# A change to a kernel

A Trainium2 kernel in raw Bass. Each change is traced through the code before it is run; then its result is given, and at the end why.

## The inputs

From the reference program:

~~~python
kernel_name = 'mk_adj_preln_d2_adj_r2_c1e627'
_drawn_inputs = setup_inputs
def setup_inputs(seed: int=0):
    np.random.seed(seed)
    _w = jnp.asarray
    def _rec_inputs():
        import jax
        import jax.numpy as jnp
        _gk = jax.random.key(seed)
        x = -0.000929 + 1 * jax.random.normal(jax.random.fold_in(_gk, 1), (8192, 128), jnp.float32)
        _w = (1.0 + jnp.arange(8192, dtype=jnp.float32)) ** (-0.5)
        _w = _w / _w.mean()
        _pij = jnp.clip(0.000244141 * _w[:, None] * _w[None, :], 0.0, 1.0)
        _a = jax.random.uniform(jax.random.fold_in(_gk, 2), (8192, 8192)) < _pij
        adj = _a.astype(jnp.int32)
        return (x, adj)
    x, adj = _rec_inputs()
    def _L0_gnn_setup():
        import jax, jax.numpy as jnp
        import numpy as np
        NEG_INF = -1000000000.0
        key = jax.random.key(seed)
        k1, k2, k3, k4 = jax.random.split(key, 4)
        N, Fin, Fout = (4096, 128, 128)
        h = jax.random.normal(k1, (N, Fin), dtype=jnp.float32)
        adj = jax.random.randint(k2, (N, N), 0, 2, dtype=jnp.int32)
        W = jax.random.normal(k3, (Fin, Fout), dtype=jnp.float32) * (1.0 / np.sqrt(Fin))
        a = jax.random.normal(k4, (2 * Fout,), dtype=jnp.float32) * (1.0 / np.sqrt(2 * Fout))
        return {'h': h, 'adj': adj, 'W': W, 'a': a}
    _L0_gnn_all = _L0_gnn_setup()
    _L0_gnn_in = {k: v for k, v in _L0_gnn_all.items() if k in ('W', 'a')}
    del _L0_gnn_all
    def _L1_gnn_setup():
        import jax, jax.numpy as jnp
        import numpy as np
        N = 4096
        D_IN = 128
        D_OUT = 128
        ALPHA = 0.2
        NEG = -9000000000000000.0
        key = jax.random.key(seed)
        k1, k2, k3, k4 = jax.random.split(key, 4)
        input = jax.random.normal(k1, (N, D_IN), dtype=jnp.float32)
        adj = jax.random.randint(k2, (N, N), 0, 2, dtype=jnp.int32)
        lim_w = 1.414 * np.sqrt(6.0 / (D_IN + D_OUT))
        W = jax.random.uniform(k3, (D_IN, D_OUT), jnp.float32, -lim_w, lim_w)
        lim_a = 1.414 * np.sqrt(6.0 / (2 * D_OUT + 1))
        a = jax.random.uniform(k4, (2 * D_OUT, 1), jnp.float32, -lim_a, lim_a)
        return {'input': input, 'adj': adj, 'W': W, 'a': a}
    _L1_gnn_all = _L1_gnn_setup()
    _L1_gnn_in = {k: v for k, v in _L1_gnn_all.items() if k in ('W', 'a')}
    del _L1_gnn_all
    return {'x': x, 'adj': adj, 'L0_gnn_W': _L0_gnn_in['W'], 'L0_gnn_a': _L0_gnn_in['a'], 'L1_gnn_W': _L1_gnn_in['W'], 'L1_gnn_a': _L1_gnn_in['a']}
def setup_inputs(seed=0):
    import zlib
    import numpy as np
    out = dict(_drawn_inputs(seed))
    spreads = {}
    factors = {}
    for name, (base, spread) in spreads.items():
        noise = np.random.default_rng([zlib.crc32(name.encode()), seed]).standard_normal(out[name].shape)
        drawn = base * np.exp(spread * noise) if base else spread * noise
        out[name] = jnp.asarray(drawn.astype(out[name].dtype))
    for name, factor in factors.items():
        out[name] = (out[name] * factor).astype(out[name].dtype)
    return out
~~~

## The kernel

This version passes the check below. Parts that the changes do not touch are left out, as marked.

~~~python
from contextlib import ExitStack
import numpy as np
import concourse.bass as bass
from concourse import mybir
from concourse.alu_op_type import AluOpType as ALU
ACT = mybir.ActivationFunctionType
AX = mybir.AxisListType
F32 = mybir.dt.float32
BF16 = mybir.dt.bfloat16
I32 = mybir.dt.int32
U16 = mybir.dt.uint16
P = 128
WORD = 16
NW = P // WORD
FIND = 8
DEAL = 4
WIDE, SLIM = 4, 2
RING = 4
CH = 4
EPS = 1e-5
ALPHA = 0.2
MASKED = -1e30
FLOOR = -1e28
BLOCK_CODE = 1 << WORD
CONSTANTS = 7
class Chain:
    def __init__(self, eng, sem):
        self.eng, self.sem, self.n = eng, sem, 0
    def done(self, ins):
        ins.then_inc(self.sem, 1)
        self.n += 1
    def wait(self):
        self.eng.wait_ge(self.sem, self.n)
    def link(self, ins):
        self.done(ins)
        self.wait()
    def restart(self):
        if self.n:
            self.wait()
            self.eng.sem_clear(self.sem)
            self.n = 0
def gat_two_layers(nc, x, adj, W0, a0, W1, a1, ident_c, code_c, bitmask_c, block_c, lane_c, iota_c, before_c, out):
    N, F = x.shape
    T = N // P
    T2 = T // 2
    NC2 = T // CH // 2
    LD = 4
    LW = N // LD
    LB = LW // P
    VW = F + 3
    QC, KC, ONE = F, F + 1, F + 2
    VS = VW + 1
    NP = T // 2
    WP = min(10, NP)
    SL = max(-(-T // g) * g for g in (WIDE, SLIM, DEAL))
    PW = NW + 1
    NG = -(-T // SLIM)
    table = nc.dram_tensor("value_table", [N, VS], F32, kind="Internal").ap()
    x1 = nc.dram_tensor("x_between_layers", [N, F], F32, kind="Internal").ap()
    layer_in, layer_out = [x, x1], [x1, out]
    with ExitStack() as ctx:
        def sb(name, shape, dt=F32):
            return ctx.enter_context(nc.sbuf_tensor(name, shape, dt))
        def sem(name):
            return ctx.enter_context(nc.semaphore(name))
        def sem2(name):
            return [sem(f"{name}{i}") for i in range(2)]
        ident = sb("ident", [P, P])
        ones = sb("ones", [P, P])
        code_f = sb("code_f", [P, NW])
        code = sb("code", [P, NW], BF16)
        bitmask = sb("bitmask", [P, P], U16)
        blockcode = sb("blockcode", [P, T])
# ... lines 74 to 78 left out
        WT = sb("WT", [P, P])
# ... lines 80 to 83 left out
        vrow = sb("vrow", [P, 2, CH, VS])
        vsum = sb("vsum", [P, CH, VS])
        qcol = sb("qcol", [P, T])
        sumrep = sb("sumrep", [P, VS])
        gathered = sb("gathered", [P, max(RING * 2 * WIDE * VS, (LD + 1) * LW)])
        rows = gathered[:, 0:RING * 2 * WIDE * VS].rearrange("p (r t s w) -> p r t s w", r=RING, t=2, s=WIDE)
        adj_in = gathered[:, 0:LD * LW].bitcast(I32).rearrange("p (k n) -> p k n", k=LD)
        a01 = gathered[:, LD * LW:(LD + 1) * LW].bitcast(BF16).rearrange("p (k n) -> p k n", k=2)
        occ = sb("occ", [P, T])
        occ01 = sb("occ01", [P, T])
        base = sb("base", [P, T])
        cnt = sb("cnt", [P, 2])
        codes = sb("codes", [P, NW, T])
        top = sb("top", [P, NW, FIND])
        topi = sb("topi", [P, NW, FIND], I32)
        rank = sb("rank", [P, 1])
        unused = sb("unused", [P, FIND])
        place = sb("place", [P, FIND], I32)
        to_lane = sb("to_lane", [P, FIND], I32)
        less_lane = sb("less_lane", [P, FIND])
        to_slot = sb("to_slot", [P, FIND], I32)
        at_slot = sb("at_slot", [P, FIND, DEAL])
        item = sb("item", [P, FIND, PW])
        items = sb("items", [P, FIND, DEAL, PW])
        lane_dist = sb("lane_dist", [P, FIND, P])
# ... lines 109 to 111 left out
        nmax = sb("nmax", [1, 1])
        words = sb("words", [P, T, SL, NW], U16)
        idx = sb("idx", [P, T, SL], U16)
        nfind = sb("nfind", [1, T], I32)
        nslots = sb("nslots", [1, T], I32)
        npair = sb("npair", [1, NP], I32)
# ... lines 118 to 140 left out
        ps = ctx.enter_context(nc.psum_tensor("ps", [P, 8, 512], F32))
        kT = [ps[:, b, 0:2 * P].rearrange("p (t i) -> p t i", t=2) for b in range(2)]
        mrep = [ps[:, b, 2 * P:4 * P].rearrange("p (t i) -> p t i", t=2) for b in range(2)]
        qrep = [ps[:, 2 + b, 0:2 * P].rearrange("p (t i) -> p t i", t=2) for b in range(2)]
        prod = [ps[:, 4 + b, :].rearrange("p (t w) -> p t w", t=2)[:, :, 0:VW] for b in range(2)]
        s_const, s_memset, s_W, s_init = sem("s_const"), sem("s_memset"), sem("s_W"), sem("s_init")
        s_wt, s_wts, s_wa, s_was = sem("s_wt"), sem("s_wts"), sem("s_wa"), sem("s_was")
        s_var, s_std = sem2("s_var"), sem2("s_std")
        s_xin, s_h, s_hT, s_hTs = sem2("s_xin"), sem2("s_h"), sem2("s_hT"), sem2("s_hTs")
        s_wh, s_vrow, s_q, s_vs, s_tab = sem2("s_wh"), sem2("s_vrow"), sem2("s_q"), sem2("s_vs"), sem2("s_tab")
        s_sum, s_sumrep = sem("s_sum"), sem("s_sumrep")
        s_adj = [sem(f"s_adj{i}") for i in range(LD)]
        s_conv = [sem(f"s_conv{i}") for i in range(LD)]
        s_pack, s_code, s_cnt, s_cntT = sem2("s_pack"), sem2("s_code"), sem2("s_cnt"), sem2("s_cntT")
        s_place, s_dist, s_lane, s_items, s_dealt = sem("s_place"), sem("s_dist"), sem("s_lane"), sem("s_items"), sem("s_dealt")
        s_slots, s_packed = sem("s_slots"), sem("s_packed")
        s_idx, s_rows, s_zq = [[sem(f"{n}{r}") for r in range(RING)] for n in ("s_idx", "s_rows", "s_zq")]
        s_kr, s_kT, s_mb, s_mrep = [[sem(f"{n}{r}") for r in range(RING)] for n in ("s_kr", "s_kT", "s_mb", "s_mrep")]
        s_d, s_p, s_pv, s_fall, s_corr = [[sem(f"{n}{r}") for r in range(RING)] for n in ("s_d", "s_p", "s_pv", "s_fall", "s_corr")]
        s_qb, s_qrep, s_hmin, s_em, s_fin = sem("s_qb"), sem("s_qrep"), sem("s_hmin"), sem("s_em"), sem("s_fin")
        s_xres, s_out = sem2("s_xres"), sem2("s_out")
        s_held = sem("s_held")
        s_vchain, s_gchain = sem("s_vchain"), sem("s_gchain")
        def each_pair(eng, body):
            def straight(pairs):
                for p in pairs:
                    body(p, p % RING, p % 2, WIDE if p < WP else SLIM)
            def loop(first, last, width):
                if last > first:
                    with eng.Fori(0, (last - first) // RING) as j:
                        for i in range(RING):
                            p = first + i
                            body(j * RING + p, p % RING, p % 2, width)
# ... lines 174 to 179 left out
        def half(p):
            return p // 2
        def registers(eng, name, start):
            regs = [eng.alloc_register(f"{name}{r}") for r in range(RING)]
            for r in regs:
                eng.reg_mov(r, start)
            return regs
        def chunk(dram, c):
            return dram[bass.ds(c * (CH * P), CH * P), :].rearrange("(q p) f -> p q f", p=P)
        def credit(eng, *sems):
            for s in sems:
                eng.sem_inc(s, 1)
        def hold(eng, s, value):
            eng.wait_ge(s, value)
            eng.sem_inc(s_held, 1)
        block = ctx.enter_context(nc.Block())
        @block.sync
        def _(sp):
# ... lines 198 to 204 left out
            def load_x(layer):
                with sp.Fori(0, NC2) as cc:
                    for b in range(2):
                        sp.wait_ge(s_h[b], layer * NC2 + cc + 1)
                        sp.dma_start(xin[:, b], chunk(layer_in[layer], 2 * cc + b)).then_inc(s_xin[b], 16)
                        if b == 1:
                            store_values(layer, cc)
            def store_values(layer, cc):
                for b in range(2):
                    sp.wait_ge(s_vrow[b], layer * NC2 + cc + 2)
                    sp.dma_start(chunk(table, 2 * cc + b), vrow[:, b]).then_inc(s_tab[b], 16)
            def load_adj():
                with sp.Fori(0, T2) as tt:
                    for b in range(2):
                        t = 2 * tt + b
                        for k in range(LD):
                            sp.wait_ge(s_conv[k], t + 1)
                            sp.dma_start(adj_in[:, k], adj[bass.ds(t * P, P), k * LW:(k + 1) * LW]).then_inc(s_adj[k], 16)
            def pair_rows(dram, p):
                return dram[bass.ds(p * (2 * P), 2 * P), :].rearrange("(t i) f -> i t f", t=2)
            def residual_and_store(layer):
                def store(p, b):
                    sp.wait_ge(s_fin, layer * NP + p + 3)
                    sp.dma_start(pair_rows(layer_out[layer], p), obuf[:, b]).then_inc(s_out[b], 16)
                def body(p, r, b, G):
                    sp.wait_ge(s_fin, layer * NP + p + 1)
                    sp.dma_start(xres[:, b], pair_rows(layer_in[layer], p)).then_inc(s_xres[b], 16)
                    if isinstance(p, int) and p == 0:
                        return
                    store(p - 1, 1 - b)
# ... lines 235 to 244 left out
        def _(pool):
            chain = Chain(pool, s_gchain)
            unit = registers(pool, "pool_unit", 1)
            def sum_values(layer):
                chain.link(pool.memset(vsum[:, :, :], 0.0))
                chain.restart()
                with pool.Fori(0, NC2) as cc:
                    for b in range(2):
                        pool.wait_ge(s_vrow[b], layer * NC2 + cc + 2)
                        ins = pool.tensor_tensor(vsum[:, :, 0:VW], vsum[:, :, 0:VW], vrow[:, b, :, 0:VW], ALU.add)
                        chain.link(ins)
                        pool.sem_inc(s_vs[b], 1)
                    chain.restart()
            def gather(layer):
                for b in range(2):
                    pool.wait_ge(s_tab[b], 16 * NC2 * (layer + 1))
                def gather_group(p, r, g, G):
                    u = pool.snap(unit[r])
                    hold(pool, s_pv[r], u)
                    pool.tensor_copy(idxs[:, r, :, 0:G], idx[:, bass.ds(2 * p, 2), bass.ds(g * G, G)]).then_inc(s_idx[r], 1)
                    n = [pool.value_load(nslots[0:1, bass.ds(2 * p + i, 1)], min_val=1, max_val=T) for i in range(2)]
                    hold(pool, s_idx[r], u)
# ... lines 267 to 274 left out
                def body(p, r, b, G):
                    n = pool.value_load(npair[0:1, bass.ds(p, 1)], min_val=1, max_val=T)
                    with pool.Fori(0, (n + G - 1) // G) as g:
                        gather_group(p, r, g, G)
# ... lines 279 to 289 left out
        def _(act):
            unit = registers(act, "act_unit", 1)
            landed = registers(act, "act_landed", 0)
            def project(layer):
                with act.Fori(0, NC2) as cc:
                    c = layer * NC2 + cc
                    for b in range(2):
                        act.wait_ge(s_var[b], c + 1)
                        act.activation(stat[:, 2, :], stat[:, 2, :], ACT.Sqrt).then_inc(s_std[b], 1)
                        act.wait_ge(s_hT[b], c + 2)
                        act.activation(hT[:, b, :], ps[:, b, :], ACT.Copy).then_inc(s_hTs[b], 1)
                        with act.If(c > 0):
                            hold(act, s_tab[b], 16 * c)
                        act.wait_ge(s_wh[b], c + 1)
                        act.wait_ge(s_vs[b], c + 1)
                        act.wait_ge(s_q[b], c + 1)
                        wh = ps[:, 2 + 2 * b:4 + 2 * b, :].rearrange("p k (h w) -> p (k h) w", h=2)
                        act.activation(vrow[:, b, :, 0:F + 2], wh[:, :, 0:F + 2], ACT.Copy).then_inc(s_vrow[b], 1)
                        act.wait_ge(s_vrow[b], c + 2)
                        act.activation(qcol[:, bass.ds((2 * cc + b) * CH, CH)], vrow[:, b, :, QC], ACT.Copy).then_inc(s_q[b], 1)
            def attend(layer):
                def score(p, r, b, g, G):
                    more = act.value_load(ngather[0:1, bass.ds(g, 1), bass.ds(p, 1)], min_val=0, max_val=32 * G)
                    act.reg_add(landed[r], landed[r], more)
                    act.wait_ge(s_rows[r], act.snap(landed[r]))
                    for i in range(2):
                        for s in range(G):
                            ins = act.activation(sc[:, b, i, s, :], qrep[b][:, i, :], ACT.Identity,
                                                 bias=rows[:, r, i, s, KC:KC + 1])
                    ins.then_inc(s_zq[r], 1)
                def spread_query(p, b):
                    act.activation(qb[:, b], qcol[:, bass.ds(2 * p, 2)][:, :, None].to_broadcast([P, 2, P]),
                                   ACT.Copy).then_inc(s_qb, 1)
                def exponentials(r, b, G):
                    u = act.snap(unit[r])
                    act.wait_ge(s_d[r], u)
                    act.activation(pr[:, b, :, 0:G], sc[:, b, :, 0:G], ACT.Exp).then_inc(s_p[r], 1)
                    act.sem_inc(s_corr[r], 1)
                    act.reg_add(unit[r], unit[r], 1)
                def later_groups(p, r, b, n, G):
                    with act.Fori(1, (n + G - 1) // G) as g:
                        score(p, r, b, g, G)
                        u = act.snap(unit[r])
                        act.wait_ge(s_fall[r], u)
                        act.activation(corr[:, b], m_fall[:, b], ACT.Exp).then_inc(s_corr[r], 1)
                        act.wait_ge(s_d[r], u)
                        act.wait_ge(s_pv[r], u)
                        act.activation(pr[:, b, :, 0:G], sc[:, b, :, 0:G], ACT.Exp).then_inc(s_p[r], 1)
                        act.reg_add(unit[r], unit[r], 1)
                def first_score(p, r, b, G):
                    act.wait_ge(s_qrep, layer * NP + p + 1)
                    score(p, r, b, 0, G)
                    if not (isinstance(p, int) and p == NP - 1):
                        spread_query(p + 1, 1 - b)
                def elu_exponential(p, b):
                    act.wait_ge(s_hmin, layer * NP + p + 1)
                    act.activation(hmin[:, b], hmin[:, b], ACT.Exp).then_inc(s_em, 1)
                def body(p, r, b, G):
                    if isinstance(p, int) and p == 0:
                        spread_query(0, 0)
                        first_score(p, r, b, G)
                        return
                    r1, b1 = (r - 1) % RING, 1 - b
                    G1 = WIDE if isinstance(p, int) and p == WP else G
                    if T <= G1:
                        first_score(p, r, b, G)
                        exponentials(r1, b1, G1)
                        elu_exponential(p - 1, b1)
                        return
                    n = act.value_load(npair[0:1, bass.ds(p - 1, 1)], min_val=1, max_val=T)
                    with act.If(n > G1):
                        exponentials(r1, b1, G1)
# ... lines 362 to 370 left out
                if T > G:
                    n = act.value_load(npair[0:1, NP - 1:NP], min_val=1, max_val=T)
                    with act.If(n > G):
                        later_groups(NP - 1, r, b, n, G)
                elu_exponential(NP - 1, b)
            def pack():
                turn = act.alloc_register("act_turn")
                act.reg_mov(turn, 1)
                def lanes():
                    u = act.snap(turn)
                    act.wait_ge(s_place, u)
                    for s in range(FIND):
                        ins = act.activation(lane_dist[:, s, :], iota[:, :], ACT.Abs, bias=less_lane[:, s:s + 1])
                    ins.then_inc(s_dist, 1)
                    act.wait_ge(s_dist, u)
                    act.activation(at_lane[:, :, :], lane_dist[:, :, :], ACT.Relu, bias=1.0, scale=-1.0).then_inc(s_lane, 1)
                    act.reg_add(turn, turn, 1)
                with act.Fori(0, T) as t:
                    lanes()
                    n = act.value_load(nfind[0:1, bass.ds(t, 1)], min_val=1, max_val=T)
                    if T > FIND:
                        with act.If(n > FIND):
                            with act.Fori(1, (n + FIND - 1) // FIND):
                                lanes()
            credit(act, *s_hTs, *s_vrow, *s_q)
            project(0)
            pack()
            act.wait_ge(s_packed, 1)
            attend(0)
            project(1)
            attend(1)
        @block.vector
        def _(dve):
            chain = Chain(dve, s_vchain)
            unit = registers(dve, "dve_unit", 1)
            def init():
                dve.memset(ones[:, :], 1.0).then_inc(s_memset, 1)
                chain.done(dve.memset(vrow[:, :, :, VW - 1:VS], 1.0))
                chain.done(dve.memset(acc[:, :, :, :], 0.0))
                dve.wait_ge(s_const, 16 * CONSTANTS)
                chain.link(dve.tensor_copy(code[:, :], code_f[:, :]))
# ... lines 412 to 420 left out
            def layernorm(layer):
                with dve.Fori(0, NC2) as cc:
                    c = layer * NC2 + cc
                    for b in range(2):
# ... lines 425 to 437 left out
                        dve.scalar_tensor_tensor(hrow[:, b], cen[:, :, :], 0.0, stat[:, 3, :, None].to_broadcast([P, CH, F]),
                                                 ALU.max, ALU.mult).then_inc(s_h[b], 1)
                    chain.restart()
            def value_sums(layer):
                dve.wait_ge(s_sum, layer + 1)
                dve.tensor_copy(sumrep[:, 0:VW], ps[:, 7, 0:VW]).then_inc(s_sumrep, 1)
                dve.wait_ge(s_sumrep, layer + 1)
            deal = registers(dve, "dve_deal", 1)[0]
            def places(b):
                chain.link(dve.tensor_scalar(unused[:, :], iota[:, 0:FIND], cnt[:, b:b + 1], float(T * P), ALU.is_ge, ALU.mult))
                chain.link(dve.scalar_tensor_tensor(place[:, :], iota[:, 0:FIND], rank[:, 0:1], unused[:, :], ALU.add, ALU.add))
                chain.done(dve.tensor_scalar(to_lane[:, :], place[:, :], P - 1, None, ALU.bitwise_and))
                chain.done(dve.tensor_scalar(to_slot[:, :], place[:, :], P.bit_length() - 1, None, ALU.logical_shift_right))
                chain.wait()
                chain.link(dve.tensor_scalar(less_lane[:, :], to_lane[:, :], -1.0, None, ALU.mult))
                dve.sem_inc(s_place, 1)
            def find():
                for w in range(NW):
                    chain.done(dve.max(top[:, w, :], codes[:, w, :]))
                chain.wait()
                chain.link(dve.tensor_copy(topi[:, :, :], top[:, :, :]))
                parts = topi[:, :, :].bitcast(U16).rearrange("p w (s h) -> p s w h", h=2)
                chain.done(dve.tensor_copy(item[:, :, 0:NW], parts[:, :, :, 0]))
                chain.done(dve.tensor_scalar(item[:, :, NW], parts[:, :, 0, 1], float(P), lane[:, 0:1], ALU.mult, ALU.add))
            def send_items():
                chain.link(dve.tensor_tensor(at_slot[:, :, :], to_slot[:, :, None].to_broadcast([P, FIND, DEAL]),
                                             iota[:, None, 0:DEAL].to_broadcast([P, FIND, DEAL]), ALU.is_equal))
                dve.tensor_tensor(items[:, :, :, :], item[:, :, None, :].to_broadcast([P, FIND, DEAL, PW]),
                                  at_slot[:, :, :, None].to_broadcast([P, FIND, DEAL, PW]), ALU.mult).then_inc(s_items, 1)
            def take_dealt():
                hold(dve, s_dealt, dve.snap(deal))
                dve.reg_add(deal, deal, 1)
            def dealt_at(e):
                return dealt[:, bass.ds(e * DEAL, DEAL), :]
            dealt_ps = ps[:, 4, 0:DEAL * PW].rearrange("p (s w) -> p s w", s=DEAL)
            def keep_dealt(t, e):
                chain.done(dve.tensor_scalar(words[:, bass.ds(t, 1), bass.ds(e * DEAL, DEAL), :].rearrange("p t s w -> p (t s) w"),
                                             dealt_at(e)[:, :, 0:NW], -1.0, float(2 ** WORD - 1), ALU.mult, ALU.add))
                chain.done(dve.tensor_copy(idx[:, bass.ds(t, 1), bass.ds(e * DEAL, DEAL)].rearrange("p t s -> p (t s)"),
                                           dealt_at(e)[:, :, NW]))
            def next_deal():
                chain.link(dve.tensor_scalar(to_slot[:, :], to_slot[:, :], -float(DEAL), None, ALU.add))
            def further_deals(t, b):
                n = dve.value_load(load[0:1, bass.ds(t, 1)], min_val=0, max_val=2 * T)
                chain.restart()
                with dve.If(n > FIND):
                    rounds = (dve.value_load(nfind[0:1, bass.ds(t, 1)], min_val=1, max_val=T) + FIND - 1) // FIND
                    deals = (dve.value_load(nslots[0:1, bass.ds(t, 1)], min_val=1, max_val=T) + DEAL - 1) // DEAL
                    with dve.If(deals > 1):
                        with dve.Fori(1, deals) as e:
                            next_deal()
                            send_items()
                            take_dealt()
                            chain.link(dve.tensor_copy(dealt_at(e), dealt_ps))
                            chain.restart()
                    if T > FIND:
                        with dve.If(rounds > 1):
                            with dve.Fori(1, rounds):
                                for w in range(NW):
                                    chain.done(dve.match_replace(codes[:, w, :], top[:, w, :], codes[:, w, :], 0.0))
                                chain.done(dve.tensor_scalar(cnt[:, b:b + 1], cnt[:, b:b + 1], -float(FIND), None, ALU.add))
                                chain.done(dve.tensor_scalar(rank[:, :], rank[:, :], float(FIND), None, ALU.add))
                                chain.wait()
                                places(b)
                                find()
                                chain.restart()
                                with dve.Fori(0, deals) as e:
                                    send_items()
                                    take_dealt()
                                    chain.done(dve.tensor_tensor(dealt_at(e), dealt_at(e), dealt_ps, ALU.add))
                                    next_deal()
                                    chain.restart()
                    with dve.If(deals > 1):
                        with dve.Fori(1, deals) as e:
                            keep_dealt(t, e)
                            chain.restart()
            def pack():
                def convert(t, k):
                    dve.wait_ge(s_adj[k], 16 * (t + 1))
                    dve.wait_ge(s_pack[k % 2], 2 * t + k // 2 + 1)
                    dve.tensor_scalar(a01[:, k % 2, :], adj_in[:, k, :], 0.0, None, ALU.is_gt).then_inc(s_conv[k], 1)
                def count_slots(t, b):
                    pc = ps[:, 2 + b, :]
                    dve.wait_ge(s_cntT[b], half(t) + 1)
                    chain.done(dve.tensor_reduce(nmax[:, :], pc[0:1, 0:P], AX.X, ALU.max))
                    chain.done(dve.tensor_scalar(total[:, 0:1], pc[0:1, P + 1:P + 2], float(P - 1), None, ALU.add))
                    chain.done(dve.tensor_copy(rank[:, :], pc[:, P:P + 1]))
                    chain.wait()
                    chain.done(dve.tensor_scalar(nfind[0:1, bass.ds(t, 1)], nmax[:, :], 1.0, None, ALU.max))
                    chain.link(dve.tensor_scalar(total[:, 1:2], total[:, 0:1], P.bit_length() - 1, None, ALU.logical_shift_right))
                    chain.link(dve.tensor_scalar(nslots[0:1, bass.ds(t, 1)], total[:, 1:2], 1.0, None, ALU.max))
                    chain.done(dve.scalar_tensor_tensor(load[0:1, bass.ds(t, 1)], total[:, 1:2], float(FIND / DEAL), nmax[:, :],
                                                        ALU.mult, ALU.max))
                def keep_slots(t, b):
                    take_dealt()
                    chain.link(dve.tensor_copy(dealt_at(0), dealt_ps))
                    if T > min(FIND, DEAL):
                        further_deals(t, b)
                    keep_dealt(t, 0)
                def body(t, b, before, after):
                    pk = ps[:, 1 - b, 0:T * NW]
                    if after:
                        convert(t, 0)
                    if before:
                        for h in range(2):
                            dve.wait_ge(s_pack[h], 2 * (t - 1) + 3)
                        chain.done(dve.tensor_reduce(occ[:, :], pk.rearrange("p (c w) -> p c w", w=NW), AX.X, ALU.max))
                    if after:
                        convert(t, 1)
                    if before:
                        chain.wait()
                        chain.done(dve.scalar_tensor_tensor(base[:, :], occ[:, :], 0.0, blockcode[:, :], ALU.is_gt, ALU.mult))
                        chain.link(dve.tensor_scalar(occ01[:, :], occ[:, :], 0.0, None, ALU.is_gt))
                        if not (isinstance(t, int) and t == 1):
                            keep_slots(t - 2, b)
                        dve.tensor_reduce(cnt[:, 1 - b:2 - b], occ01[:, :], AX.X, ALU.add).then_inc(s_cnt[1 - b], 1)
                        dve.tensor_tensor(codes[:, :, :], pk.rearrange("p (c w) -> p w c", w=NW),
                                          base[:, None, :].to_broadcast([P, NW, T]), ALU.add).then_inc(s_code[1 - b], 1)
                    if after:
                        convert(t, 2)
                    if before:
                        hold(dve, s_code[1 - b], half(t - 1) + 2)
                        count_slots(t - 1, 1 - b)
                        places(1 - b)
                        find()
                        chain.wait()
                        send_items()
                    if after:
                        convert(t, 3)
                    chain.restart()
                body(0, 0, False, True)
                body(1, 1, True, True)
                with dve.Fori(0, T2 - 1) as j:
                    for i in (2, 3):
                        body(2 * j + i, i % 2, True, True)
                body(T, 0, True, False)
                keep_slots(T - 1, 1)
                pairs = nslots[:, :].rearrange("o (p i) -> o p i", i=2)
                chain.done(dve.tensor_reduce(npair[:, :], pairs, AX.X, ALU.max))
                for first, last, G in ((0, WP, WIDE), (WP, NP, SLIM)):
                    for g in range(-(-T // G) if last > first else 0):
                        tiles = slice(2 * first, 2 * last)
                        chain.link(dve.tensor_scalar(clip[:, tiles], nslots[:, tiles], float(-g * G), 0.0, ALU.add, ALU.max))
                        chain.link(dve.tensor_scalar(clip[:, tiles], clip[:, tiles], float(G), 16.0, ALU.min, ALU.mult))
                        with nc.allow_low_precision(reason="small whole numbers"):
                            chain.link(dve.tensor_reduce(ngather[:, g, first:last],
                                                         clip[:, tiles].rearrange("o (p i) -> o p i", i=2), AX.X, ALU.add))
                chain.done(dve.memset(gathered[:, 0:RING * 2 * WIDE * VS], 0.0))
                chain.restart()
                dve.sem_inc(s_packed, 1)
            def attend(layer):
                def mask_and_max(p, r, b, g, G):
                    u = dve.snap(unit[r])
                    wd = words[:, bass.ds(2 * p, 2), bass.ds(g * G, G), :].rearrange("p t s w -> p t (s w)")
                    for i in range(2):
                        chain.done(dve.tensor_tensor(
                            bits[:, i, 0:G * P].rearrange("p (x j) -> p x j", j=WORD),
                            wd[:, i, :, None].to_broadcast([P, G * NW, WORD]),
                            bitmask[:, 0:WORD][:, None, :].to_broadcast([P, G * NW, WORD]), ALU.bitwise_and))
                    chain.wait()
                    dve.wait_ge(s_zq[r], u)
                    x = sc[:, b, :, 0:G].rearrange("p t s i -> p t (s i)")
                    chain.link(dve.scalar_tensor_tensor(x, bits[:, :, 0:G * P], MASKED, x, ALU.mult, ALU.add))
                    chain.link(dve.scalar_tensor_tensor(x, x, ALPHA, x, ALU.mult, ALU.max))
                    dve.tensor_reduce(kr[:, b], sc[:, b, :, 0:G].rearrange("p t s i -> p t i s"), AX.X, ALU.max).then_inc(s_kr[r], 1)
                def row_max(r, b, first):
                    u = dve.snap(unit[r])
                    dve.wait_ge(s_kT[r], u)
                    chain.link(dve.tensor_reduce(found[:, b], kT[b], AX.X, ALU.max))
                    if first:
                        dve.memset(corr[:, b], 0.0).then_inc(s_fall[r], 1)
                        chain.link(dve.tensor_scalar(m_run[:, b], found[:, b], FLOOR, None, ALU.max))
                    else:
                        chain.link(dve.tensor_tensor(m_new[:, b], found[:, b], m_run[:, b], ALU.max))
                        dve.tensor_tensor(m_fall[:, b], m_run[:, b], m_new[:, b], ALU.subtract).then_inc(s_fall[r], 1)
                        dve.wait_ge(s_fall[r], u)
                        chain.link(dve.tensor_copy(m_run[:, b], m_new[:, b]))
                    dve.tensor_copy(mb[:, b], m_run[:, b, :, None].to_broadcast([P, 2, P])).then_inc(s_mb[r], 1)
                def less_max(r, b, G, later=False):
                    u = dve.snap(unit[r])
                    if later:
                        dve.wait_ge(s_corr[r], u)
                    dve.wait_ge(s_fall[r], u)
                    dve.wait_ge(s_mrep[r], u)
                    dve.tensor_tensor(sc[:, b, :, 0:G], sc[:, b, :, 0:G], mrep[b][:, :, None, :].to_broadcast([P, 2, G, P]),
                                      ALU.subtract).then_inc(s_d[r], 1)
                    dve.reg_add(unit[r], unit[r], 1)
                def accumulate(r, b):
                    dve.wait_ge(s_pv[r], dve.snap(unit[r]))
                    for i in range(2):
                        chain.done(dve.scalar_tensor_tensor(acc[:, b, i, :], acc[:, b, i, :], corr[:, b, i:i + 1],
                                                            prod[b][:, i, :], ALU.mult, ALU.add))
                    chain.wait()
# ... lines 631 to 644 left out
                def add_residual(p, b):
                    dve.wait_ge(s_em, layer * NP + p + 1)
                    chain.link(dve.scalar_tensor_tensor(num[:, b], num[:, b], 0.0, hmin[:, b], ALU.max, ALU.add))
                    dve.wait_ge(s_xres[b], 16 * (layer * (NP // 2) + half(p) + 1))
                    if layer or not isinstance(p, int) or p > 1:
                        dve.wait_ge(s_out[b], 16 * (layer * (NP // 2) + half(p)))
                    dve.scalar_tensor_tensor(obuf[:, b], num[:, b], -1.0, xres[:, b], ALU.add, ALU.add).then_inc(s_fin, 1)
                def body(p, r, b, G):
# ... lines 653 to 659 left out
                    less_max(r, b, G)
                    n = dve.value_load(npair[0:1, bass.ds(p, 1)], min_val=1, max_val=T)
                    chain.restart()
                    if T > G:
                        with dve.If(n > G):
                            with dve.Fori(1, (n + G - 1) // G) as g:
                                accumulate(r, b)
                                mask_and_max(p, r, b, g, G)
# ... lines 668 to 673 left out
                chain.restart()
            credit(dve, *s_h, *s_conv, *s_code, s_fin, s_fin)
            init()
            layernorm(0)
# ... lines 678 to 685 left out
        def _(pe):
            unit = registers(pe, "pe_unit", 1)
            deal, turn = registers(pe, "pe_deal", 1)[0:2]
            def weights():
                pe.wait_ge(s_const, 16 * CONSTANTS)
                pe.wait_ge(s_memset, 1)
                pe.wait_ge(s_W, 16 * 4)
                for l in range(2):
                    if l:
                        pe.wait_ge(s_was, 2 * l)
                    pe.transpose(ps[:, 0, 0:P], Wx[l][:, 0:F], ident[:, :]).then_inc(s_wt, 1)
                    pe.wait_ge(s_wts, l + 1)
                    pe.matmul(ps[:, 1, 0:2], WT[:, :], acol[l][:, :], start=True, stop=True).then_inc(s_wa, 1)
                pe.wait_ge(s_was, 4)
            def project(layer):
                with pe.Fori(0, NC2) as cc:
                    c = layer * NC2 + cc
                    for b in range(2):
                        pe.wait_ge(s_h[b], c + 2)
                        pe.wait_ge(s_hTs[b], c + 1)
                        for q in range(CH):
                            ins = pe.transpose(ps[:, b, q * P:(q + 1) * P], hrow[:, b, q, :], ident[:, :])
                        ins.then_inc(s_hT[b], 1)
                        pe.wait_ge(s_hTs[b], c + 2)
                        pe.wait_ge(s_vrow[b], c + 1)
                        for q in range(CH):
                            ins = pe.matmul(ps[:, 2 + 2 * b + q // 2, (q % 2) * 256:(q % 2) * 256 + F + 2],
                                            hT[:, b, q * P:(q + 1) * P], Wx[layer][:, :], start=True, stop=True)
                        ins.then_inc(s_wh[b], 1)
                for b in range(2):
                    pe.wait_ge(s_vs[b], NC2 * (layer + 1) + 1)
                for q in range(CH):
                    ins = pe.matmul(ps[:, 7, 0:VW], ones[:, :], vsum[:, q, 0:VW], start=(q == 0), stop=(q == CH - 1))
                ins.then_inc(s_sum, 1)
                pe.wait_ge(s_sumrep, layer + 1)
            def pack():
                def words_of(t, b):
                    pe.wait_ge(s_code[b], half(t) + 1)
                    for k in range(LD):
                        pe.wait_ge(s_conv[k], t + 2)
                        for c in range(LB):
                            at = (k * LB + c) * NW
                            ins = pe.matmul(ps[:, b, at:at + NW], a01[:, k % 2, c * P:(c + 1) * P], code[:, :],
                                            start=True, stop=True)
                        ins.then_inc(s_pack[k % 2], 1)
                        if k == 1 and not (isinstance(t, int) and t == 0):
                            counts_of(t - 1, 1 - b)
                    if not (isinstance(t, int) and t == 0):
                        deal_out()
                        further_deals(t - 1)
                def counts_of(t, b):
                    pe.wait_ge(s_cnt[b], half(t) + 1)
                    n = cnt[:, b:b + 1]
                    pe.transpose(ps[0:1, 2 + b, 0:P], n, ident[:, :])
                    pe.matmul(ps[:, 2 + b, P:P + 1], lanes_before[:, :], n, start=True, stop=True)
                    pe.matmul(ps[0:1, 2 + b, P + 1:P + 2], n, ones[:, 0:1], start=True, stop=True).then_inc(s_cntT[b], 1)
                def deal_out():
                    pe.wait_ge(s_items, pe.snap(deal))
                    pe.wait_ge(s_lane, pe.snap(turn))
                    for s in range(FIND):
                        ins = pe.matmul(ps[:, 4, 0:DEAL * PW], at_lane[:, s, :], items[:, s].rearrange("p d w -> p (d w)"),
                                        start=(s == 0), stop=(s == FIND - 1))
                    ins.then_inc(s_dealt, 1)
                    pe.reg_add(deal, deal, 1)
                def further_deals(t):
                    if T <= min(FIND, DEAL):
                        pe.reg_add(turn, turn, 1)
                        return
                    n = pe.value_load(load[0:1, bass.ds(t, 1)], min_val=0, max_val=2 * T)
                    with pe.If(n > FIND):
                        rounds = (pe.value_load(nfind[0:1, bass.ds(t, 1)], min_val=1, max_val=T) + FIND - 1) // FIND
                        deals = (pe.value_load(nslots[0:1, bass.ds(t, 1)], min_val=1, max_val=T) + DEAL - 1) // DEAL
                        with pe.If(deals > 1):
                            with pe.Fori(1, deals):
                                deal_out()
                        pe.reg_add(turn, turn, 1)
                        if T > FIND:
                            with pe.If(rounds > 1):
                                with pe.Fori(1, rounds):
                                    with pe.Fori(0, deals):
                                        deal_out()
                                    pe.reg_add(turn, turn, 1)
                    with pe.Else():
                        pe.reg_add(turn, turn, 1)
                words_of(0, 0)
                with pe.Fori(0, T2 - 1) as j:
                    for i in (1, 2):
                        words_of(2 * j + i, i % 2)
                words_of(T - 1, 1)
                counts_of(T - 1, 1)
                deal_out()
                further_deals(T - 1)
            def attend(layer):
                def group(r, b, G, first_of=None):
                    u = pe.snap(unit[r])
                    if first_of is not None and not (isinstance(first_of, int) and first_of == NP - 1):
                        spread_query(first_of + 1, 1 - b)
                    pe.wait_ge(s_kr[r], u)
                    for i in range(2):
                        ins = pe.transpose(kT[b][:, i, :], kr[:, b, i, :], ident[:, :])
                    ins.then_inc(s_kT[r], 1)
# ... lines 787 to 797 left out
                def spread_query(p, b):
                    pe.wait_ge(s_qb, layer * NP + p + 1)
                    for i in range(2):
                        ins = pe.matmul(qrep[b][:, i, :], qb[:, b, i, :], ident[:, :], start=True, stop=True)
                    ins.then_inc(s_qrep, 1)
                def body(p, r, b, G):
                    if isinstance(p, int) and p == 0:
                        spread_query(0, 0)
                    group(r, b, G, p)
                    if T > G:
                        n = pe.value_load(npair[0:1, bass.ds(p, 1)], min_val=1, max_val=T)
                        with pe.If(n > G):
                            with pe.Fori(1, (n + G - 1) // G) as g:
                                group(r, b, G)
                each_pair(pe, body)
            credit(pe, *s_hT, *s_pack, *s_pv)
            weights()
            project(0)
# ... lines 816 to 819 left out
def kernel(x, adj, L0_gnn_W, L0_gnn_a, L1_gnn_W, L1_gnn_a):
    import concourse.bacc as bacc
    from concourse.bass_utils import run_bass_kernel_spmd
    x, adj = np.ascontiguousarray(x), np.ascontiguousarray(adj)
    T = x.shape[0] // P
    i = np.arange(P)
    code = np.where(i[:, None] // WORD == np.arange(NW)[None, :], 2.0 ** (i[:, None] % WORD), 0.0).astype(np.float32)
    arrays = {
        "in_x": x, "in_adj": adj,
# ... lines 829 to 839 left out
    args = [nc.dram_tensor(k, a.shape, mybir.dt.from_np(a.dtype), kind="ExternalInput").ap() for k, a in arrays.items()]
    out = nc.dram_tensor("out_x", x.shape, F32, kind="ExternalOutput").ap()
# ... lines 842 to 844 left out
~~~

## The check

Each version is built for the chip and then run in the instruction-level simulator with its race detector on. The run must end, and the outputs must be finite and agree with the reference within bounds. A version can fail by a data race, a semaphore race, a deadlock, NaN or inf, wrong values, a read of memory that it has not written, or a refusal by the build. The simulator fills memory that was never written with NaN and refuses most reads of bytes that still belong to an earlier tile.

## Change 1, to the kernel above

~~~diff
--- before.py
+++ after.py
@@ -93,7 +93,7 @@
         occ01 = sb("occ01", [P, T])
         base = sb("base", [P, T])
         cnt = sb("cnt", [P, 2])
-        codes = sb("codes", [P, NW, T])
+        codes = sb("codes", [P, 2, NW, T])
         top = sb("top", [P, NW, FIND])
         topi = sb("topi", [P, NW, FIND], I32)
         rank = sb("rank", [P, 1])
@@ -152,7 +152,7 @@
         s_adj = [sem(f"s_adj{i}") for i in range(LD)]
         s_conv = [sem(f"s_conv{i}") for i in range(LD)]
         s_pack, s_code, s_cnt, s_cntT = sem2("s_pack"), sem2("s_code"), sem2("s_cnt"), sem2("s_cntT")
-        s_place, s_dist, s_lane, s_items, s_dealt = sem("s_place"), sem("s_dist"), sem("s_lane"), sem("s_items"), sem("s_dealt")
+        s_relu, s_place, s_dist, s_lane, s_items, s_dealt = sem("s_relu"), sem("s_place"), sem("s_dist"), sem("s_lane"), sem("s_items"), sem("s_dealt")
         s_slots, s_packed = sem("s_slots"), sem("s_packed")
         s_idx, s_rows, s_zq = [[sem(f"{n}{r}") for r in range(RING)] for n in ("s_idx", "s_rows", "s_zq")]
         s_kr, s_kT, s_mb, s_mrep = [[sem(f"{n}{r}") for r in range(RING)] for n in ("s_kr", "s_kT", "s_mb", "s_mrep")]
@@ -385,13 +385,28 @@
                     act.wait_ge(s_dist, u)
                     act.activation(at_lane[:, :, :], lane_dist[:, :, :], ACT.Relu, bias=1.0, scale=-1.0).then_inc(s_lane, 1)
                     act.reg_add(turn, turn, 1)
-                with act.Fori(0, T) as t:
-                    lanes()
-                    n = act.value_load(nfind[0:1, bass.ds(t, 1)], min_val=1, max_val=T)
+                def convert(t):
+                    act.wait_ge(s_adj[1], 16 * (t + 1))
+                    act.wait_ge(s_pack[1], 2 * t + 1)
+                    act.activation(a01[:, 1, :], adj_in[:, 1, :], ACT.Relu).then_inc(s_relu, 1)
+                    act.wait_ge(s_relu, t + 1)
+                    act.activation(a01[:, 1, :], a01[:, 1, :], ACT.Sign).then_inc(s_conv[1], 1)
+                def further_lanes(t):
                     if T > FIND:
+                        n = act.value_load(nfind[0:1, bass.ds(t, 1)], min_val=1, max_val=T)
                         with act.If(n > FIND):
                             with act.Fori(1, (n + FIND - 1) // FIND):
                                 lanes()
+                convert(0)
+                convert(1)
+                lanes()
+                with act.Fori(2, T) as t:
+                    convert(t)
+                    further_lanes(t - 2)
+                    lanes()
+                further_lanes(T - 2)
+                lanes()
+                further_lanes(T - 1)
             credit(act, *s_hTs, *s_vrow, *s_q)
             project(0)
             pack()
@@ -451,9 +466,9 @@
                 chain.wait()
                 chain.link(dve.tensor_scalar(less_lane[:, :], to_lane[:, :], -1.0, None, ALU.mult))
                 dve.sem_inc(s_place, 1)
-            def find():
+            def find(b):
                 for w in range(NW):
-                    chain.done(dve.max(top[:, w, :], codes[:, w, :]))
+                    chain.done(dve.max(top[:, w, :], codes[:, b, w, :]))
                 chain.wait()
                 chain.link(dve.tensor_copy(topi[:, :, :], top[:, :, :]))
                 parts = topi[:, :, :].bitcast(U16).rearrange("p w (s h) -> p s w h", h=2)
@@ -465,7 +480,7 @@
                 dve.tensor_tensor(items[:, :, :, :], item[:, :, None, :].to_broadcast([P, FIND, DEAL, PW]),
                                   at_slot[:, :, :, None].to_broadcast([P, FIND, DEAL, PW]), ALU.mult).then_inc(s_items, 1)
             def take_dealt():
-                hold(dve, s_dealt, dve.snap(deal))
+                dve.wait_ge(s_dealt, dve.snap(deal))
                 dve.reg_add(deal, deal, 1)
             def dealt_at(e):
                 return dealt[:, bass.ds(e * DEAL, DEAL), :]
@@ -494,12 +509,12 @@
                         with dve.If(rounds > 1):
                             with dve.Fori(1, rounds):
                                 for w in range(NW):
-                                    chain.done(dve.match_replace(codes[:, w, :], top[:, w, :], codes[:, w, :], 0.0))
+                                    chain.done(dve.match_replace(codes[:, b, w, :], top[:, w, :], codes[:, b, w, :], 0.0))
                                 chain.done(dve.tensor_scalar(cnt[:, b:b + 1], cnt[:, b:b + 1], -float(FIND), None, ALU.add))
                                 chain.done(dve.tensor_scalar(rank[:, :], rank[:, :], float(FIND), None, ALU.add))
                                 chain.wait()
                                 places(b)
-                                find()
+                                find(b)
                                 chain.restart()
                                 with dve.Fori(0, deals) as e:
                                     send_items()
@@ -542,24 +557,22 @@
                         for h in range(2):
                             dve.wait_ge(s_pack[h], 2 * (t - 1) + 3)
                         chain.done(dve.tensor_reduce(occ[:, :], pk.rearrange("p (c w) -> p c w", w=NW), AX.X, ALU.max))
-                    if after:
-                        convert(t, 1)
                     if before:
                         chain.wait()
                         chain.done(dve.scalar_tensor_tensor(base[:, :], occ[:, :], 0.0, blockcode[:, :], ALU.is_gt, ALU.mult))
                         chain.link(dve.tensor_scalar(occ01[:, :], occ[:, :], 0.0, None, ALU.is_gt))
-                        if not (isinstance(t, int) and t == 1):
-                            keep_slots(t - 2, b)
                         dve.tensor_reduce(cnt[:, 1 - b:2 - b], occ01[:, :], AX.X, ALU.add).then_inc(s_cnt[1 - b], 1)
-                        dve.tensor_tensor(codes[:, :, :], pk.rearrange("p (c w) -> p w c", w=NW),
+                        dve.tensor_tensor(codes[:, 1 - b], pk.rearrange("p (c w) -> p w c", w=NW),
                                           base[:, None, :].to_broadcast([P, NW, T]), ALU.add).then_inc(s_code[1 - b], 1)
                     if after:
                         convert(t, 2)
                     if before:
                         hold(dve, s_code[1 - b], half(t - 1) + 2)
+                        if not (isinstance(t, int) and t == 1):
+                            keep_slots(t - 2, b)
                         count_slots(t - 1, 1 - b)
                         places(1 - b)
-                        find()
+                        find(1 - b)
                         chain.wait()
                         send_items()
                     if after:
@@ -729,10 +742,11 @@
                                             start=True, stop=True)
                         ins.then_inc(s_pack[k % 2], 1)
                         if k == 1 and not (isinstance(t, int) and t == 0):
+                            if not (isinstance(t, int) and t == 1):
+                                further_deals(t - 2)
                             counts_of(t - 1, 1 - b)
                     if not (isinstance(t, int) and t == 0):
                         deal_out()
-                        further_deals(t - 1)
                 def counts_of(t, b):
                     pe.wait_ge(s_cnt[b], half(t) + 1)
                     n = cnt[:, b:b + 1]
@@ -768,10 +782,11 @@
                     with pe.Else():
                         pe.reg_add(turn, turn, 1)
                 words_of(0, 0)
+                words_of(1, 1)
                 with pe.Fori(0, T2 - 1) as j:
-                    for i in (1, 2):
+                    for i in (2, 3):
                         words_of(2 * j + i, i % 2)
-                words_of(T - 1, 1)
+                further_deals(T - 2)
                 counts_of(T - 1, 1)
                 deal_out()
                 further_deals(T - 1)
~~~

### Trace

1. The hunks in order.
- `codes` becomes `[P, 2, NW, T]`.
- One new semaphore, `s_relu`.
- ACT `pack` gains `convert(t)` for slab k=1 (`adj_in[:, 1]`, `a01[:, 1]`, `s_adj[1]`, `s_pack[1]`, `s_conv[1]`), and `lanes()` is reordered with `further_lanes`.
- `find(b)` indexes `codes[:, b]`.
- `take_dealt` waits plainly instead of through `hold`.
- `match_replace` and the nested `find` take `b`.
- DVE `body` loses `convert(t, 1)`, writes `codes[:, 1 - b]`, and moves `keep_slots(t - 2, b)` behind the hold on `s_code`.
- PE `words_of` moves `further_deals` to after k=1 as `further_deals(t - 2)`.
- The PE outer loop covers (0), (1), then i in (2, 3), with a `further_deals(T - 2)` at the end.

2. Sizes: N=8192, so T=64, T2=32, LD=4, LW=2048. `codes` grows by 8·64·4 = 2048 bytes per partition, and one semaphore joins roughly 115. Growth is small, so no sum is needed.

3. Legality of ACT `convert`. The input is int32 in SBUF, the output bf16 in SBUF, then Sign in place on bf16. The Trainium skill page on ScalarE gives fp32 internal compute and lists relu and sign among functions of 1 ULP. It does not state an int32 input for an ACTIVATE. Entries are 0 or 1, so Relu then Sign gives 0 or 1, as `is_gt` did. No bias is passed; Sqrt and Exp are already issued that way. Relu to Sign on one engine is ordered by `act.wait_ge(s_relu, t + 1)`, with `s_relu` at t+1 after trip t.

4. Is `a01[:, 1]` overwritten early? `s_pack[1]` starts at 1 by the PE credit. Tile 0: ACT waits 1, PE k=1 makes it 2, DVE `convert(0, 3)` waits 2·0+1+1 = 2, PE k=3 makes it 3. Tile 1: ACT waits 3. Tile 63: ACT waits 127, which is reached after tile 62's k=3. Both writers alternate through PE, which itself waits on `s_conv[1]` or `s_conv[3]`. Closed by `act.wait_ge(s_pack[1], 2 * t + 1)`.

5. Is `s_conv[1]` a semaphore race, now that DVE credits it and ACT increments it? SP's load 0 waits `s_conv[1]` ≥ 1, which only the DVE credit can meet, because ACT's first increment waits on `s_adj[1]` ≥ 16 from that load. For tile t, SP waits t+1 and PE waits t+2; the credit plus t+1 ACT increments gives t+2. Each count has one source history.

6. Does SP's reload race with the ACT read? Load t+1 waits `s_conv[1]` ≥ t+2, raised by Sign of tile t, which itself waited for Relu's read. At the end the memset of `gathered[:, 0:4224]` covers `adj_in[:, 1]` (words 2048 to 4095). DVE `body(T)` has waited `s_pack[1]` ≥ 129, hence PE k=1 of tile 63, hence ACT's last Sign. Ordered.

7. Order of deals. PE: `words_of(0)`, `words_of(1)` (`counts_of(0)`, `deal_out` for tile 0), then t=2: k=0, k=1, `further_deals(0)`, `counts_of(1)`, k=2, k=3, `deal_out` for tile 1. The loop has j=0..30, so t=2..63. After it come `further_deals(62)`, `counts_of(63)`, `deal_out` for 63 and `further_deals(63)`. DVE: `body(1)` sends tile 0's items; `body(2)` runs `keep_slots(0)`, then `count_slots(1)`, `places`, `find`, `send_items`; `body(64)` handles 62 and 63, then `keep_slots(63, 1)`. ACT: `lanes` for 0, then at t: `convert(t)`, `further_lanes(t-2)`, `lanes` for t-1; the tail does `further_lanes(62)`, `lanes` for 63, `further_lanes(63)`. All three sequences agree in number and order.

8. Can the three engines deadlock at a middle tile, t=10? DVE `body(10)` waits `s_pack` ≥ 21, met by tile 9's words, then raises `s_cnt` and `s_code` and runs `convert(10, 2)` once PE's k=0 is done. It then enters `keep_slots(8)`. The first deal of tile 8 came at the end of PE `words_of(9)`. If tile 8 needs more, PE must reach `further_deals(8)`, past k=1 of tile 10, needing `s_conv[1]` ≥ 12.
ACT's `convert(10)` needs `s_pack[1]` ≥ 21 and load (10, 1). It stands behind `lanes` for tile 8, fired by `body(9)`. None of these needs `keep_slots(8)` to finish. ACT is then in `further_lanes(8)` just when DVE runs `places(b)` for it. PE `counts_of(9)` follows and meets DVE `count_slots(9)`. No cycle. SP's load (10, 1) needs `convert(9, 0)` and ACT's tile 9 for its waits, plus (9, 3), which needs `convert(8, 3)`; all are past.

9. First trips: ACT `convert(1)` precedes `lanes` for tile 0. It needs tile 0's k=3, which needs DVE `convert(0, 3)`, in `body(0)`, and nothing from `lanes`. `body(1)` then gets `s_cntT` from `words_of(1)` after k=1, available once `convert(1)` is done. Closed.

10. What did the move of `keep_slots` expose? Between the old and new places stand the writes of `cnt[:, 1 - b]` and `codes`. `further_deals(t-2, b)` works on `cnt[:, b]` and `codes[:, b]`; t-2 has parity b, so they are the other halves. `keep_slots(T-1, 1)` uses half 1, and 63 is odd. `rank`, `top`, `place`, `to_slot` and `item` still hold tile t-2, since `count_slots(t-1)`, `places` and `find(1 - b)` come later. The old single `codes` would have been overwritten; the second half prevents it. Reads of `codes[:, 1 - b]` follow `hold(dve, s_code[1 - b], half(t - 1) + 2)`.

11. Buffers shared across engines. `at_lane` is rewritten by `lanes` only after `s_place`, raised after DVE has taken every deal of the former tile or, inside `keep_slots`, of the former round, so PE's reads are complete. `dealt_ps` in bank 4: PE's next `deal_out` waits on `s_items`, sent after DVE's linked copy of the earlier deal. Bank 2+(1-b) is written by `counts_of(t-1)` after `s_cnt[1-b]`, itself after DVE's read for t-3. Word banks keep the wait on `s_code[b]`. No bank is met by two engines at once.

12. Register reads. PE's `load`, `nslots` and `nfind` for t-2 were written before tile t-2's `send_items`, whose `s_items` PE waited on in `words_of(t-1)`. ACT's `nfind[t-2]` is read after `lanes` for t-2 waited on `s_place`. `turn` on PE is raised once between tile t-2's deals and tile t-1's first, as before.

13. `take_dealt`: the lost part is only `sem_inc(s_held, 1)`, and no printed line waits on `s_held`. The wait uses a snap taken before `reg_add(deal, deal, 1)`, and `tensor_copy` still follows it on the DVE queue. `chain.restart()` leaves n at 0 on every branch of the If, and the later `chain.wait` in `count_slots` covers `keep_dealt(t, 0)`.

14. Forecast: no race, cycle or wrong index follows from the printed lines. The riskiest new access is ACT's write of `a01[:, 1]`, shared with DVE's slab 3, closed by `act.wait_ge(s_pack[1], 2 * t + 1)` and PE's `s_conv` waits. The int32 ACTIVATE input remains unconfirmed. A pass is expected.

Verdict before the run: it passes the check (chance of passing: 83 in 100).

### Result

The version passed the check.

## Why change 1 passed

A near version deadlocked:

~~~text
DeadlockException: Deadlock detected!
simulate(): machine quiescent with 15 timeline(s) still parked — deadlock:
  Core 0: DVE waits for PE, PE waits for DVE.
  The program has branches, so an instruction said to be still to come may never run.
  Core 0: DVE is stuck at I-873
~~~

From that version to this one:

~~~diff
--- before.py
+++ after.py
@@ -392,16 +392,20 @@
                     act.wait_ge(s_relu, t + 1)
                     act.activation(a01[:, 1, :], a01[:, 1, :], ACT.Sign).then_inc(s_conv[1], 1)
-                def lanes_of(t):
-                    lanes()
-                    n = act.value_load(nfind[0:1, bass.ds(t, 1)], min_val=1, max_val=T)
+                def further_lanes(t):
                     if T > FIND:
+                        n = act.value_load(nfind[0:1, bass.ds(t, 1)], min_val=1, max_val=T)
                         with act.If(n > FIND):
                             with act.Fori(1, (n + FIND - 1) // FIND):
                                 lanes()
                 convert(0)
-                with act.Fori(1, T) as t:
+                convert(1)
+                lanes()
+                with act.Fori(2, T) as t:
                     convert(t)
-                    lanes_of(t - 1)
-                lanes_of(T - 1)
+                    further_lanes(t - 2)
+                    lanes()
+                further_lanes(T - 2)
+                lanes()
+                further_lanes(T - 1)
             credit(act, *s_hTs, *s_vrow, *s_q)
             project(0)
@@ -739,8 +743,9 @@
                         ins.then_inc(s_pack[k % 2], 1)
                         if k == 1 and not (isinstance(t, int) and t == 0):
+                            if not (isinstance(t, int) and t == 1):
+                                further_deals(t - 2)
                             counts_of(t - 1, 1 - b)
                     if not (isinstance(t, int) and t == 0):
                         deal_out()
-                        further_deals(t - 1)
                 def counts_of(t, b):
                     pe.wait_ge(s_cnt[b], half(t) + 1)
@@ -778,8 +783,9 @@
                         pe.reg_add(turn, turn, 1)
                 words_of(0, 0)
+                words_of(1, 1)
                 with pe.Fori(0, T2 - 1) as j:
-                    for i in (1, 2):
+                    for i in (2, 3):
                         words_of(2 * j + i, i % 2)
-                words_of(T - 1, 1)
+                further_deals(T - 2)
                 counts_of(T - 1, 1)
                 deal_out()
~~~

The easiest place to break was DVE's move of `keep_slots(t - 2, b)` to after `convert(t, 2)`. That convert waits `s_pack[0]` ≥ 2t+2, so PE must first finish k=0 of tile t. PE therefore may not wait for tile t-2's further items before that point.

Here `further_deals(t - 2)` stands after k=1 inside `words_of(t)`, so k=0 is already issued when PE blocks on `pe.wait_ge(s_items, pe.snap(deal))`. DVE gets its count, passes the hold on `s_code` and sends the items.

The near version kept `further_deals(t-1)` at the end of `words_of(t)`. For a tile with `load` above `FIND`, PE waited there for items that DVE sends only after the next tile's `convert(t + 1, 2)`, which needs a k=0 still behind PE's wait. That matches "DVE waits for PE, PE waits for DVE". The message names no wait for I-873; the wait on `s_pack[0]` is likely.

ACT's order matters too: PE's k=1 of tile t needs `convert(t)`, so `further_lanes(t - 2)` comes after it. The near ACT order ran tile t-2's extra lanes before `convert(t)`, which would block PE where `nfind` exceeds `FIND` and a further deal must come before the last of those lanes (`deals` above 1, or `rounds` above 2); that order with the new PE code is not run. The deciding rule, that a wait holds up what follows it on the same engine, rests on the Trainium skill, page "PSUM — Partial Sum Buffer": the ScalarE and VectorE queues are strict FIFO, and matmuls start and complete in program order.

The trace in hindsight. The forecast was right. Step 8 decided it: it has DVE run `convert(10, 2)` "once PE's k=0 is done" and only then enter `keep_slots(8)`, with PE's `further_deals(8)` past k=1 of tile 10. Its 21 and 12 recount from a credit of 1: 1+2·10 for `s_pack`, and 1+11 for `s_conv[1]`. Step 7's trips (2 to 63) and step 6's 129 and 4224 recount as well. 

The open doubt of step 3, an int32 input to an ACTIVATE, is settled for the build and the simulator only; on a chip it is not run. No deciding step rests on a left-out line.

To carry over. When a consumer's block is moved behind a later wait on one engine, check that the partner engine's matching block also moves behind the instruction that meets that wait, and that a third engine which feeds the partner ahead of its block does not first wait on the moved block.
